# A change to a kernel

A Trainium2 kernel in raw Bass. Each change is traced through the code before it is run; then its result is given, and at the end why.

## The inputs

From the reference program:

~~~python
kernel_name = 'mk_xattn_seq_d1_seqx_r2_879c67'
_drawn_inputs = setup_inputs
def setup_inputs(seed: int=0):
    np.random.seed(seed)
    _w = jnp.asarray
    def _rec_inputs():
        import jax
        import jax.numpy as jnp
        _rk = jax.random.key(seed)
        x = 7.22e-05 + 1 * jax.random.normal(jax.random.fold_in(_rk, 1), (32, 256, 1024), jnp.float32)
        _lenS = 256 - jax.random.randint(jax.random.fold_in(_rk, 7), (32,), 0, max(1, 256 // 4) + 1, jnp.int32)
        _lenS2 = 256 - jax.random.randint(jax.random.fold_in(_rk, 8), (32,), 0, max(1, 256 // 4) + 1, jnp.int32)
        _ctx_2048P = jax.random.normal(jax.random.fold_in(_rk, 11), (32, 16, 1024), jnp.float32)
        _ctx_2048c = jax.random.dirichlet(jax.random.fold_in(_rk, 511), 0.3 * jnp.ones((16,), jnp.float32), (32, 256))
        _ctx_2048t = jnp.einsum('bsk,bkd->bsd', _ctx_2048c, _ctx_2048P)
        _ctx_2048t = _ctx_2048t * jax.lax.rsqrt(jnp.mean(jnp.square(_ctx_2048t)) + 1e-12) * 0.953939
        ctx_2048 = 4.13588e-05 + 0.999923 * (_ctx_2048t + 0.3 * jax.random.normal(jax.random.fold_in(_rk, 611), (32, 256, 1024), jnp.float32))
        return (x, ctx_2048)
    x, ctx_2048 = _rec_inputs()
    def _L0_xattn_setup():
        import jax, jax.numpy as jnp
        import numpy as np
        B, C, N = (8, 256, 1024)
        key = jax.random.key(seed)
        ks = jax.random.split(key, 7)
        s = 1.0 / np.sqrt(C)
        return {'x': jax.random.normal(ks[0], (B, C, N), dtype=jnp.float32), 'y': jax.random.normal(ks[1], (B, C, N), dtype=jnp.float32), 'w_qk': jax.random.normal(ks[2], (C, C), dtype=jnp.float32) * s, 'w_v': jax.random.normal(ks[3], (C, C), dtype=jnp.float32) * s, 'b_v': jax.random.normal(ks[4], (C,), dtype=jnp.float32) * s, 'w_t': jax.random.normal(ks[5], (C, C), dtype=jnp.float32) * s, 'b_t': jax.random.normal(ks[6], (C,), dtype=jnp.float32) * s}
    _L0_xattn_all = _L0_xattn_setup()
    _L0_xattn_in = {k: v for k, v in _L0_xattn_all.items() if k in ('w_qk', 'w_v', 'b_v', 'w_t', 'b_t')}
    del _L0_xattn_all
    return {'x': x, 'ctx_2048': ctx_2048, 'L0_xattn_w_qk': _L0_xattn_in['w_qk'], 'L0_xattn_w_v': _L0_xattn_in['w_v'], 'L0_xattn_b_v': _L0_xattn_in['b_v'], 'L0_xattn_w_t': _L0_xattn_in['w_t'], 'L0_xattn_b_t': _L0_xattn_in['b_t']}
def setup_inputs(seed=0):
    import zlib
    import numpy as np
    out = dict(_drawn_inputs(seed))
    spreads = {}
    factors = {}
    for name, (base, spread) in spreads.items():
        noise = np.random.default_rng([zlib.crc32(name.encode()), seed]).standard_normal(out[name].shape)
        drawn = base * np.exp(spread * noise) if base else spread * noise
        out[name] = jnp.asarray(drawn.astype(out[name].dtype))
    for name, factor in factors.items():
        out[name] = (out[name] * factor).astype(out[name].dtype)
    return out
~~~

## The kernel

This version passes the check below. Parts that the changes do not touch are left out, as marked.

~~~python
import concourse.bass as bass
from concourse import mybir
from concourse.alu_op_type import AluOpType as ALU
from contextlib import ExitStack
FP32 = mybir.dt.float32
FP32R = mybir.dt.float32r
ACT = mybir.ActivationFunctionType
AX = mybir.AxisListType
P = 128
Q = 32
BANK = 512
EPS = 1e-07
BIG = 3.0e38
WARM = 4
DMA = 16
Y_A11, Y_A12, Y_A22, Y_S1, Y_S2, Y_S3, Y_S4 = range(7)
B_11, B_N22, B_N21, B_T1, B_T2N, B_T4, B_T3 = range(7)
EV_S1, EV_U2, EV_U3, EV_S5 = range(4)
T_1, T_2N, T_4, T_3 = range(4)
def xattn_kernel(nc: bass.Bass, x: bass.AP, y: bass.AP, w_qk: bass.AP, w_v: bass.AP, b_v: bass.AP,
                 w_t_T: bass.AP, b_t: bass.AP, out: bass.AP):
    B, C, N = x.shape
    KT = C // P
    NT = N // P
    NP = NT // 2
    NH = N // BANK
# ... lines 27 to 32 left out
    with ctx:
        def sb(name, shape, dt=FP32):
            return ctx.enter_context(nc.sbuf_tensor(name, shape, dt))
        def sem(name):
            return ctx.enter_context(nc.semaphore(name))
        g_hi, g_lo = sb("g_hi", [P, KT, C], FP32R), sb("g_lo", [P, KT, C], FP32R)
        wtT_hi, wtT_lo = sb("wtT_hi", [P, KT, C], FP32R), sb("wtT_lo", [P, KT, C], FP32R)
        x_sb = [sb(f"x_sb{i}", [P, KT, N]) for i in range(2)]
        x_hi = [sb(f"x_hi{i}", [P, KT, N], FP32R) for i in range(2)]
        x_lo = [sb(f"x_lo{i}", [P, KT, N], FP32R) for i in range(2)]
        y_raw = sb("y_raw", [P, 8, BANK])
        y_hi, y_lo = sb("y_hi", [P, 7, BANK], FP32R), sb("y_lo", [P, 7, BANK], FP32R)
        gx_hi, gx_lo = sb("gx_hi", [P, 7, BANK], FP32R), sb("gx_lo", [P, 7, BANK], FP32R)
        neg_b11 = sb("neg_b11", [P, BANK])
        ev = sb("ev", [P, 4, BANK])
        t_raw = ev
# ... lines 49 to 52 left out
        colsum = sb("colsum", [P, N])
        turn_buf = sb("turn_buf", [P, N])
        res = sb("res", [P, KT, N])
        sb("gap_hnT", [P, 112])
        hnT_hi, hnT_lo = sb("hnT_hi", [P, KT, C], FP32R), sb("hnT_lo", [P, KT, C], FP32R)
        bv_sb, bt_sb = sb("bv_sb", [P, KT]), sb("bt_sb", [P, KT])
        eps_wb, bias, neg_bias = sb("eps_wb", [P, KT]), sb("bias", [P, KT]), sb("neg_bias", [P, KT])
# ... lines 60 to 63 left out
        wqk_sb = res[:, 0, 0:KT * C].rearrange("p (k c) -> p k c", k=KT)
        wv_sb = res[:, 0, KT * C:2 * KT * C].rearrange("p (k c) -> p k c", k=KT)
        wtT_sb = res[:, 1, 0:KT * C].rearrange("p (k c) -> p k c", k=KT)
        pv = ctx.enter_context(nc.psum_tensor("pv", [P, KT, N], FP32))
        row_a = ctx.enter_context(nc.psum_tensor("row_a", [P, N], FP32))
        row_b = ctx.enter_context(nc.psum_tensor("row_b", [P, N], FP32))
        left, right = slice(0, BANK), slice(BANK, N)
        bank_a, bank_e = row_a[:, left], row_a[:, right]
        bank_c, bank_b = row_b[:, left], row_b[:, right]
        wqk_in, weights_in, y_in = sem("wqk_in"), sem("weights_in"), sem("y_in")
        x_in = [sem(f"x_in{kt}") for kt in range(KT)]
        out_stored = [sem(f"out_stored{mt}") for mt in range(KT)]
        zeros_made, eps_made = sem("zeros_made"), sem("eps_made")
        setup_mm, setup_dve = sem("setup_mm"), sem("setup_dve")
        setup_y, g_split, t_lo_first = sem("setup_y"), sem("g_split"), sem("t_lo_first")
        a_hi_done, a_lo_done = sem("a_hi_done"), sem("a_lo_done")
        wtT_hi_done, wtT_lo_done, bias_in = sem("wtT_hi_done"), sem("wtT_lo_done"), sem("bias_in")
        g_done, z_done = sem("g_done"), sem("z_done")
        b_done, e_done, row_a_done, row_b_done = sem("b_done"), sem("e_done"), sem("row_a_done"), sem("row_b_done")
        pv_done, w_done = sem("pv_done"), sem("w_done")
        x_hi_done, y_hi_done, x_biased = sem("x_hi_done"), sem("y_hi_done"), sem("x_biased")
        neg_b11_made, gx_hi_done, t_hi_done = sem("neg_b11_made"), sem("gx_hi_done"), sem("t_hi_done")
        b_copied, e_copied = sem("b_copied"), sem("e_copied")
        exp_done, p_hi_done, z_hi_done = sem("exp_done"), sem("p_hi_done"), sem("z_hi_done")
        gx_lo_done, t_made = sem("gx_lo_done"), sem("t_made")
        max_done, inv_done = sem("max_done"), sem("inv_done")
        p_lo_done, z_lo_done, acc_done = sem("p_lo_done"), sem("z_lo_done"), sem("acc_done")
        turned, s_parted, s_gathered = sem("turned"), sem("s_parted"), sem("s_gathered")
        s_summed, s_inverted, s_shared = sem("s_summed"), sem("s_inverted"), sem("s_shared")
        s_spread = sem("s_spread")
# ... lines 94 to 104 stand in the diff
            with eng.Fori(0, (B - 4) // 2) as i:
                middle(2 * i + 2, 0)
                middle(2 * i + 3, 1)
            middle(B - 2, 0)
            last(B - 1)
        @block.sync
        def _(sp):
            def load_x(b, par, kt):
                sp.dma_start(x_sb[par][:, kt, :], x_dram[b][:, kt, :]).then_inc(x_in[kt], DMA)
            def load_y(b):
                sp.dma_start(y_raw[:, 0, :], y_dram[b][:, 0, BANK:N]).then_inc(y_in, DMA)
                sp.dma_start(y_raw[:, 2:4, :], y_dram[b][:, 1, :].rearrange("p (h n) -> p h n", h=NH)
                             ).then_inc(y_in, DMA)
                sp.dma_start(y_raw[:, 1, :], y_dram[b][:, 0, 0:BANK]).then_inc(y_in, DMA)
            def store(b, mt):
                sp.wait_ge(out_ready, KT * b + mt + 1)
                sp.dma_start(out_dram[b][:, mt, :], res[:, mt, :]).then_inc(out_stored[mt], DMA)
            def batch(b, par, first=False, last=False):
# ... lines 123 to 126 left out
                for t in range(KT):
                    if not first:
                        store(b - 1, t)
                    if not last:
                        load_x(b + 1, 1 - par, t)
            sp.dma_start(wqk_sb, by_channel(w_qk)).then_inc(wqk_in, DMA)
# ... lines 133 to 135 left out
            sp.dma_start(wtT_sb, by_channel(w_t_T)).then_inc(weights_in, DMA)
            sp.dma_start(wv_sb, by_channel(w_v)).then_inc(weights_in, DMA)
            with nc.allow_non_contiguous_dma(reason="256 biases, once"):
                sp.dma_start(bv_sb[:, :], b_v.rearrange("(k p) -> p k", p=P)).then_inc(bias_in, DMA)
                sp.dma_start(bt_sb[:, :], b_t.rearrange("(k p) -> p k", p=P)).then_inc(bias_in, DMA)
            run_batches(sp, lambda b: batch(b, 0, first=True), lambda b: batch(b, 1), batch,
                        lambda b: batch(b, 1, last=True))
            for q, mt, cols in ((3, 1, right), (0, 0, left), (2, 1, slice(0, C))):
                sp.wait_ge(last_out[q], 1)
                sp.dma_start(out_dram[B - 1][:, mt, cols], res[:, mt, cols]).then_inc(out_stored[mt], DMA)
            sp.wait_ge(out_stored[0], DMA * B)
            sp.wait_ge(out_stored[1], DMA * (B + 1))
            sp.wait_ge(last_stored, 2 * DMA)
        @block.gpsimd
        def _(pool):
            def x_low(b, par, kt):
                pool.wait_ge(x_hi_done, KT * b + kt + 1)
                nc.gpsimd.tensor_tensor(x_lo[par][:, kt, :], x_sb[par][:, kt, :],
                                        x_hi[par][:, kt, :].bitcast(FP32), ALU.subtract).then_inc(x_lo_done, 1)
            def y_sums(b):
                pool.wait_ge(y_in, 3 * DMA * (b + 1))
                nc.gpsimd.tensor_tensor(y_raw[:, 4, :], y_raw[:, 0, :], y_raw[:, 3, :], ALU.add).then_inc(summed, 1)
                nc.gpsimd.tensor_tensor(y_raw[:, 6, :], y_raw[:, 0, :], y_raw[:, 1, :], ALU.add).then_inc(summed, 1)
                pool.wait_ge(summed, 4 * b + 1)
                nc.gpsimd.tensor_tensor(y_raw[:, 5, :], y_raw[:, 4, :], y_raw[:, 1, :], ALU.add).then_inc(summed, 1)
                pool.wait_ge(summed, 4 * b + 3)
                nc.gpsimd.tensor_tensor(y_raw[:, 7, :], y_raw[:, 5, :], y_raw[:, 2, :], ALU.add).then_inc(summed, 1)
            def y_low(b, t, sums=False):
                of, cols = 3 if sums else 0, slice(t * P, (t + 1) * P)
                pool.wait_ge(y_hi_done, NP * b + t + 1)
                nc.gpsimd.tensor_tensor(y_lo[:, of:, cols], y_raw[:, 1 + of:8, cols], y_hi[:, of:, cols].bitcast(FP32),
                                        ALU.subtract).then_inc(y_lo_done, 1)
            def t_three(b):
                pool.wait_ge(t_made, 3 * b + 2)
                nc.gpsimd.tensor_tensor(t_raw[:, T_3, :], neg_b11[:, :], t_raw[:, T_2N, :],
                                        ALU.subtract).then_inc(t3_made, 1)
            def t_low(b, h, tiles=1):
                pool.wait_ge(t_hi_done, 2 * b + h + 1)
                nc.gpsimd.tensor_tensor(gx_lo[:, 3 + 2 * h:5 + 2 * h, :], t_raw[:, 2 * h:2 * h + 2, :],
                                        gx_hi[:, 3 + 2 * h:5 + 2 * h, :].bitcast(FP32),
                                        ALU.subtract).then_inc(t_lo_done, tiles)
            def batch(b, par, last=False):
                if not last:
                    y_sums(b + 1)
                    y_low(b + 1, 0)
                    for kt in range(KT):
                        x_low(b + 1, 1 - par, kt)
# ... lines 183 to 192 left out
            nc.gpsimd.tensor_tensor(y_lo[:, 0:3, 0:P], y_raw[:, 1:4, 0:P], y_hi[:, 0:3, 0:P].bitcast(FP32),
                                    ALU.subtract).then_inc(a_lo_done, 1)
            nc.gpsimd.tensor_tensor(y_raw[:, 7, :], y_raw[:, 5, :], y_raw[:, 2, :], ALU.add).then_inc(summed, 4)
# ... lines 196 to 200 left out
            pool.wait_ge(wtT_hi_done, 1)
            nc.gpsimd.tensor_tensor(wtT_lo[:, :, :], wtT_sb, wtT_hi[:, :, :].bitcast(FP32),
                                    ALU.subtract).then_inc(wtT_lo_done, 1)
            run_batches(pool, lambda b: batch(b, 0), lambda b: batch(b, 1), batch,
                        lambda b: batch(b, 1, last=True))
            for r in range(2):
                pool.wait_ge(last_scaled, r + 1)
# ... lines 208 to 213 stand in the diff
        @block.scalar
        def _(act):
            def x_high(b, par, kt, early=False):
                act.wait_ge(x_in[kt], DMA * (b + 1))
                if not early:
                    act.wait_ge(w_done, KT * (b - 1))
                nc.scalar.activation(x_hi[par][:, kt, :], x_sb[par][:, kt, :], ACT.Copy).then_inc(x_hi_done, 1)
            def x_bias(b, par, kt):
# ... lines 222 to 227 stand in the diff
                if not first:
                    act.wait_ge(row_b_done, NP * (b - 1) + t + 1)
                nc.scalar.activation(y_hi[:, of:, cols], y_raw[:, 1 + of:8, cols], ACT.Copy).then_inc(y_hi_done, 1)
            def gx_high(b, first=False):
                act.wait_ge(g_done, 4 * b + 1)
                if not first:
                    act.wait_ge(t3_made, b)
                nc.scalar.activation(neg_b11[:, :], row_b[:, left], ACT.Copy, scale=-1.0).then_inc(neg_b11_made, 1)
                nc.scalar.activation(gx_hi[:, B_11, :], row_b[:, left], ACT.Copy).then_inc(gx_hi_done, 1)
# ... lines 237 to 239 left out
                nc.scalar.activation(gx_hi[:, B_N22, :], row_a[:, left], ACT.Copy, scale=-1.0).then_inc(gx_hi_done, 1)
                act.wait_ge(g_done, 4 * b + 4)
                nc.scalar.activation(gx_hi[:, B_N21, :], row_a[:, right], ACT.Copy, scale=-1.0).then_inc(gx_hi_done, 1)
            def t_high(b, h):
# ... lines 244 to 246 left out
                nc.scalar.activation(gx_hi[:, 3 + 2 * h:5 + 2 * h, :], t_raw[:, 2 * h:2 * h + 2, :],
                                     ACT.Copy).then_inc(t_hi_done, 1)
            def z_high(b, h, first=False):
                act.wait_ge(z_done, 2 * b + h + 1)
                src = pv[:, h, :] if first else (row_b, row_a)[h][:, :]
                nc.scalar.activation(z_hi[:, h * NP:(h + 1) * NP, :],
                                     src.rearrange("p (t o) -> p t o", t=NP), ACT.Copy).then_inc(z_hi_done, 1)
            def copy_b(b, t, n, to, scale):
                act.wait_ge(b_done, 3 * (NP * b + t) + n + 1)
                nc.scalar.activation(ev[:, to, :], bank_b, ACT.Copy, scale=scale).then_inc(b_copied, 1)
# ... lines 257 to 259 left out
            def exponent(b, t, r):
                j = 2 * t + r
                act.wait_ge(max_done, NT * b + j + 1)
                nc.scalar.activation(p_sb[r][:, :], p_sb[r][:, :], ACT.Exp, scale=-1.0,
                                     bias=neg_max[:, j:j + 1], accum_out=row_sum[:, j:j + 1]).then_inc(exp_done, 1)
# ... lines 265 to 276 left out
            def pair(b, par, t, first=False, second=False, last=False):
                if t == 0 and first:
                    act.wait_ge(t_lo_first, 1)
# ... lines 280 to 282 left out
                if t == 0 and first:
                    nc.scalar.activation(wtT_hi[:, :, :], wtT_sb, ACT.Copy).then_inc(wtT_hi_done, 1)
# ... lines 285 to 305 left out
                if t >= 2 and not last:
                    x_high(b + 1, 1 - par, t - 2, early=first)
                copy_b(b, t, 2, EV_U3, 1.0)
                if t == 0 and first:
                    y_high(0, 3, first=True)
                if t == 2 and first:
                    y_high(1, 0)
# ... lines 313 to 318 stand in the diff
                    p_high(b, t, 0, first)
                if t == 2 and not last and not first:
                    y_high(b + 1, 1)
                if t == NP - 1 and last:
                    p_scaled(b, t, 0)
                if t == NP - 1:
# ... lines 325 to 327 left out
            def batch(b, par, first=False, last=False):
                for t in range(NP):
                    pair(b, par, t, first, last=last)
                if not last:
# ... lines 332 to 334 left out
                    if first:
                        act.wait_ge(setup_dve, 5)
# ... lines 337 to 343 left out
            act.wait_ge(y_in, 3 * DMA)
            nc.scalar.activation(y_hi[:, 0:3, 0:P], y_raw[:, 1:4, 0:P], ACT.Copy).then_inc(a_hi_done, 1)
            gx_high(0, first=True)
            y_high(0, 0, first=True, sums=True)
            t_high(0, 0)
            y_high(0, 1, first=True)
            t_high(0, 1)
# ... lines 351 to 360 stand in the diff
        @block.vector
        def _(dve):
            setup_steps = [0]
            def setup(ins):
                setup_steps[0] += 1
                ins.then_inc(setup_dve, 1)
                dve.wait_ge(setup_dve, setup_steps[0])
            def b_low(b, k, of, src, sign):
                dve.wait_ge(gx_hi_done, 3 * b + k + 1)
                hi = gx_hi[:, of, :].bitcast(FP32)
                if sign > 0:
                    nc.vector.tensor_tensor(gx_lo[:, of, :], src, hi, ALU.subtract).then_inc(gx_lo_done, 1)
                else:
# ... lines 374 to 380 stand in the diff
                setup(nc.vector.scalar_tensor_tensor(out=hnT_lo[:, :, :], in0=h_ps, scalar=-1.0,
                                                     in1=hnT_hi[:, :, :].bitcast(FP32), op0=ALU.mult,
                                                     op1=ALU.subtract))
            def gx_parts(b, first=False):
                b_low(b, 0, B_11, row_b[:, left], 1)
                dve.wait_ge(neg_b11_made, b + 1)
                dve.wait_ge(g_done, 4 * b + 2)
                nc.vector.tensor_tensor(t_raw[:, T_1, :], row_b[:, right], neg_b11[:, :],
                                        ALU.add).then_inc(t_made, 1)
                dve.wait_ge(t_made, 3 * b + 1)
                dve.wait_ge(gx_hi_done, 3 * b + 2)
                nc.vector.tensor_tensor(t_raw[:, T_2N, :], t_raw[:, T_1, :], row_a[:, left],
# ... lines 393 to 411 stand in the diff
                src = (row_b, row_a)[h][:, :] if b > 0 else pv[:, h, :]
                nc.vector.tensor_tensor(z_lo[:, rows, :], src.rearrange("p (t o) -> p t o", t=NP),
                                        z_hi[:, rows, :].bitcast(FP32), ALU.subtract).then_inc(z_lo_done, 1)
            def energy_out(b, t, r):
                j = 2 * t + r
                if r == 0:
# ... lines 418 to 426 left out
                nc.vector.tensor_tensor_reduce(out=p_sb[r][:, :], in0=(row_a, row_b)[r][:, :],
                                               in1=ev[:, 2 * r:2 * r + 2, :].rearrange("p k n -> p (k n)"),
                                               scale=1.0, scalar=BIG, op0=ALU.add, op1=ALU.min,
# ... lines 430 to 434 left out
            def column_sum(b, t, r):
# ... lines 436 to 438 left out
                if j == 0:
                    nc.vector.tensor_scalar(colsum[:, :], p_sb[r][:, :], inv, None, ALU.mult).then_inc(acc_done, 1)
                else:
                    dve.wait_ge(acc_done, NT * b + j)
                    nc.vector.scalar_tensor_tensor(out=colsum[:, :], in0=p_sb[r][:, :], scalar=inv,
                                                   in1=colsum[:, :], op0=ALU.mult,
                                                   op1=ALU.add).then_inc(acc_done, 1)
            def p_low(b, t, r):
                j = 2 * t + r
                dve.wait_ge(p_hi_done, NT * b + j + 1)
                nc.vector.scalar_tensor_tensor(out=p_lo[r][:, :], in0=p_sb[r][:, :], scalar=row_inv[:, j:j + 1],
                                               in1=p_hi[r][:, :].bitcast(FP32), op0=ALU.mult,
                                               op1=ALU.subtract).then_inc(p_lo_done, 1)
            def move(to, of):
                return nc.vector.tensor_reduce(to, of.rearrange("p (t a) -> p t a", a=1), AX.X, ALU.add)
            def turn(b):
                dve.wait_ge(acc_done, NT * (b + 1))
                nc.vector.transpose(turn_buf[:, :].rearrange("p (t q) -> p t q", q=Q),
                                    colsum[:, :].rearrange("p (t q) -> p t q", q=Q)).then_inc(turned, 1)
                dve.wait_ge(turned, b + 1)
                nc.vector.tensor_reduce(s_part[:, 0, :], turn_buf[:, :].rearrange("p (t q) -> p t q", q=Q), AX.X,
                                        ALU.add).then_inc(s_parted, 1)
# ... lines 461 to 463 left out
            def col_inverse(b):
                dve.wait_ge(s_gathered, (P // Q - 1) * (b + 1))
                nc.vector.tensor_reduce(s_sum[0:Q, :], s_part[0:Q, :, :].rearrange("p q t -> p t q"), AX.X,
                                        ALU.add).then_inc(s_summed, 1)
# ... lines 468 to 473 left out
                nc.vector.transpose(turn_buf[:, :].rearrange("p (t q) -> p t q", q=Q),
                                    s_inv[:, :].rearrange("p (t a) -> p t a", a=1)
                                    .to_broadcast([P, N // Q, Q])).then_inc(s_spread, 1)
            def scale(b, mt):
                dve.wait_ge(s_spread, b + 1)
                dve.wait_ge(pv_done, NT * (b + 1))
                nc.vector.scalar_tensor_tensor(out=pv[:, mt, :], in0=pv[:, mt, :], scalar=eps_wb[:, mt:mt + 1],
                                               in1=turn_buf[:, :], op0=ALU.add,
                                               op1=ALU.mult).then_inc(scaled, 1)
            def finish(b, mt):
                dve.wait_ge(w_done, KT * b + mt + 1)
                dve.wait_ge(x_biased, KT * b + mt + 1)
                if b > 0:
                    dve.wait_ge(out_stored[mt], DMA * b)
# ... lines 488 to 509 stand in the diff
                if t == 0 and b == 0:
                    z_low(0, 0)
                row_inverse(b, t, 0)
                column_sum(b, t, 0)
                if t == 0 and b > 0:
                    finish(b - 1, 0)
# ... lines 516 to 519 left out
                if b == B - 1 and t == NP - 1:
# ... lines 521 to 523 left out
                if b < B - 1 or t < NP - 1:
                    p_low(b, t, 0)
                    p_low(b, t, 1)
            def batch(b):
                for t in range(NP):
                    pair(b, t)
                if b == B - 1:
# ... lines 531 to 540 left out
            for ct in range(KT):
                g_ps = pv[:, 0, ct * BANK:ct * BANK + C]
# ... lines 543 to 545 left out
                nc.vector.tensor_tensor(g_lo[:, ct, :], g_ps, g_hi[:, ct, :].bitcast(FP32),
                                        ALU.subtract).then_inc(g_split, 1)
            dve.wait_ge(x_hi_done, KT)
            nc.vector.tensor_tensor(x_lo[0][:, KT - 1, :], x_sb[0][:, KT - 1, :],
                                    x_hi[0][:, KT - 1, :].bitcast(FP32), ALU.subtract).then_inc(x_lo_done, 1)
            dve.wait_ge(y_in, 3 * DMA)
            nc.vector.tensor_tensor(y_raw[:, 4, :], y_raw[:, 0, :], y_raw[:, 3, :], ALU.add).then_inc(setup_y, 1)
            nc.vector.tensor_tensor(y_raw[:, 6, :], y_raw[:, 0, :], y_raw[:, 1, :], ALU.add).then_inc(setup_y, 1)
# ... lines 554 to 559 stand in the diff
            setup(nc.vector.tensor_scalar(eps_wb[:, :], wb_ps, EPS, None, ALU.mult))
# ... lines 561 to 578 stand in the diff
                return slice(h * BANK, (h + 1) * BANK)
            def rows_of(tile):
                return slice(tile * P, (tile + 1) * P)
            def product(dst, t, ya, gb, start):
                for n, (a, g) in enumerate(((y_hi, gx_hi), (y_hi, gx_lo), (y_lo, gx_hi))):
                    last = nc.tensor.matmul(dst, a[:, ya, rows_of(t)], g[:, gb, :], start=start and n == 0,
                                            stop=n == 2, skip_group_check=not start)
                return last
            def p1(b, t, first=False):
# ... lines 588 to 591 left out
                if t == 0:
                    pe.wait_ge(gx_lo_done, 3 * b + 1)
# ... lines 594 to 608 left out
            def p5(b, t, first=False):
                if t == 0 and first:
                    pe.wait_ge(t_lo_first, 1)
# ... lines 612 to 614 left out
            def p3(b, t):
                if t == 0:
                    pe.wait_ge(gx_lo_done, 3 * b + 3)
                pe.wait_ge(e_copied, NP * b + t + 1)
                return product(bank_e, t, Y_S4, B_N22, False)
            def p2(b, t):
                return product(bank_a, t, Y_A12, B_N21, True)
            def p4(b, t):
                product(bank_c, t, Y_A22, B_T4, True).then_inc(row_b_done, 1)
            g_blocks = ((0, 0, bank_c), (0, 1, bank_b), (1, 1, bank_a), (1, 0, bank_e))
            def g_block(par, k):
                half, h, dst = g_blocks[k]
                for kt in range(KT):
                    for n, (g, v) in enumerate(((g_hi, x_hi), (g_lo, x_hi), (g_hi, x_lo))):
# ... lines 629 to 646 stand in the diff
                for kt in of:
                    for n, (w, v) in enumerate(((wtT_hi, x_hi), (wtT_lo, x_hi), (wtT_hi, x_lo))):
                        last = nc.tensor.matmul(to, w[:, kt, rows_of(mt)], v[par][:, kt, cols_of(h)],
                                                start=(apart is not None and kt + n == 0),
                                                stop=(kt == KT - 1 and n == 2), skip_group_check=apart is None)
                return last
            def w_half(b, par, k):
                mt, h = k // NH, k % NH
                if k == 0:
                    pe.wait_ge(wtT_lo_done, 1)
                if h == 0:
                    pe.wait_ge(scaled, KT * b + mt + 1)
                last = w_block(par, mt, h)
                if h == NH - 1:
                    last.then_inc(w_done, 1)
            def pv_pass(b, t, r, n, first=False):
# ... lines 663 to 666 left out
                for mt in range(KT):
                    if t + r + n == 0 and first:
                        pe.wait_ge(z_lo_done, mt + 1)
                    elif t + r + n == 0:
                        pe.wait_ge(out_ready, KT * (b - 1) + mt + 1)
                    for h in range(NH):
                        whole = t < NP - 1 or r + n < 3 or mt + h < 2
                        for cols in (cols_of(h),) if whole else (slice(BANK, BANK + C), slice(BANK + C, N)):
                            last = nc.tensor.matmul(pv[:, mt, cols], z[:, j, rows_of(mt)], p[r][:, cols],
                                                    start=(t + r + n == 0),
                                                    stop=(t == NP - 1 and r == 1 and n == 2 and
                                                          cols.stop == (h + 1) * BANK))
                if n == 2:
                    last.then_inc(pv_done, 1)
            def very_first_pair():
                pe.wait_ge(t_made, 1)
                p1(0, 0, first=True)
# ... lines 684 to 710 stand in the diff
                p6(b, 0)
                p5(b, 0)
                p2(b, 0)
                p7(b, 0)
                p3(b, 0).then_inc(row_a_done, 1)
                p4(b, 0)
                for k in range(1, KT * NH):
                    w_half(b - 1, 1 - par, k)
# ... lines 719 to 734 left out
            def batch(b, par, first=False, last=False):
                if first:
                    very_first_pair()
                else:
                    first_pair(b, par)
                for t in range(1, NP):
                    next_pair(b, t, first)
                if not last:
                    pe.wait_ge(x_lo_done, KT * (b + 2))
# ... lines 744 to 746 left out
                if last:
# ... lines 748 to 751 left out
                    pe.wait_ge(max_done, NT * B)
                    for r in range(2):
# ... lines 754 to 756 left out
                        for mt in range(KT):
# ... lines 758 to 760 left out
                            if r == 1:
                                last_mm.then_inc(last_pv, 1)
                else:
# ... lines 764 to 766 left out
                    pe.wait_ge(gx_lo_done, 3 * (b + 2))
                    z_half(1 - par, 0)
                    z_half(1 - par, 1)
            pe.wait_ge(zeros_made, 1)
            for _ in range(WARM):
                nc.tensor.matmul(pv[:, 1, BANK:BANK + C], zeros[:, 0:P], zeros[:, :], start=True, stop=True)
            pe.wait_ge(wqk_in, DMA)
            for ct in range(KT):
                for kt in range(KT):
                    last = nc.tensor.matmul(pv[:, 0, ct * BANK:ct * BANK + C], wqk_sb[:, kt, rows_of(ct)],
                                            wqk_sb[:, kt, :], start=(kt == 0), stop=(kt == KT - 1))
                last.then_inc(setup_mm, 1)
            for kt in range(KT):
                pe.wait_ge(x_hi_done, kt + 1)
                for n, g in enumerate((g_hi, g_lo)):
                    pe.wait_ge(g_split, 2 * kt + n + 1)
                    for half, h, dst in g_blocks:
                        nc.tensor.matmul(dst, g[:, kt, rows_of(half)], x_hi[0][:, kt, cols_of(h)],
                                         start=(kt == 0 and n == 0), stop=False)
            pe.wait_ge(x_lo_done, KT)
            for half, h, dst in g_blocks:
                for kt in range(KT):
                    last = nc.tensor.matmul(dst, g_hi[:, kt, rows_of(half)], x_lo[0][:, kt, cols_of(h)],
                                            start=False, stop=(kt == KT - 1))
                last.then_inc(g_done, 1)
            pe.wait_ge(weights_in, 2 * DMA)
            for ct in range(KT):
                for kt in range(KT):
                    last = nc.tensor.matmul(pv[:, 0, KT * C + ct * C:KT * C + (ct + 1) * C], wv_sb[:, kt, rows_of(ct)],
                                            wtT_sb[:, kt, :], start=(kt == 0), stop=(kt == KT - 1))
            last.then_inc(setup_mm, 1)
# ... lines 798 to 806 stand in the diff
    from concourse.bass_utils import run_bass_kernel_spmd
    nc = bacc.Bacc("TRN2", target_bir_lowering=False, num_devices=1)
    given = {
        "x": x, "y": ctx_2048, "w_qk": L0_xattn_w_qk, "w_v": L0_xattn_w_v, "b_v": L0_xattn_b_v,
        "w_t_T": np.asarray(L0_xattn_w_t).T, "b_t": L0_xattn_b_t,
    }
# ... lines 813 to 821 left out
~~~

## The check

Each version is built for the chip and then run in the instruction-level simulator with its race detector on. The run must end, and the outputs must be finite and agree with the reference within bounds. A version can fail by a data race, a semaphore race, a deadlock, NaN or inf, wrong values, a read of memory that it has not written, or a refusal by the build. The simulator fills memory that was never written with NaN and refuses most reads of bytes that still belong to an earlier tile. The race detector takes semaphore waits and drains, with what follows from them, as order. Queue order serves between TensorE's matmuls and transposes, except in the row-tile case below; on another engine it does not order a compute instruction's write after an earlier compute instruction's read, whatever the distance. It also counts as data races, when nothing orders them, two engines on one PSUM bank and 32-partition quadrant, reads included; two matmuls from different row tiles of one tiling mode into one bank and quadrant; and two Pool instructions in which different Q7 cores both read or both write the same 16 partitions, the cores being counted from each operand's start partition. A wait on an engine's compute instruction covers its earlier compute instructions. Most reads of SBUF or PSUM bytes last written under another tensor's name are refused, padding included.

## Change 1, to the kernel above

~~~diff
--- before.py
+++ after.py
@@ -94,11 +94,14 @@
         scaled, out_ready = sem("scaled"), sem("out_ready")
         last_scaled, last_low, last_pv = sem("last_scaled"), sem("last_low"), sem("last_pv")
         w_apart, apart_added, last_bent = sem("w_apart"), sem("apart_added"), sem("last_bent")
+        apart_raised, apart_scaled = sem("apart_raised"), sem("apart_scaled")
         last_stored = sem("last_stored")
         last_out = [sem(f"last_out{q}") for q in range(4)]
         x_lo_done, y_lo_done = sem("x_lo_done"), sem("y_lo_done")
         summed, t3_made, t_lo_done = sem("summed"), sem("t3_made"), sem("t_lo_done")
         block = ctx.enter_context(nc.Block())
+        last_parts = ((0, left, pv[:, 0, left]), (0, right, pv[:, 0, right]),
+                      (1, slice(0, C), pv[:, 1, 0:C]), (1, slice(C, BANK), bank_a[:, 0:C]))
         def run_batches(eng, first, second, middle, last):
             first(0)
             second(1)
@@ -208,6 +211,9 @@
                 pool.wait_ge(p_hi_done, NT * B - 1 + r)
                 nc.gpsimd.tensor_tensor(p_lo[r][:, :], p_sb[r][:, :], p_hi[r][:, :].bitcast(FP32),
                                         ALU.subtract).then_inc(last_low, 1)
+            pool.wait_ge(apart_raised, 1)
+            nc.gpsimd.tensor_tensor(colsum[:, left], colsum[:, left], turn_buf[:, right],
+                                    ALU.mult).then_inc(apart_scaled, 1)
             pool.wait_ge(last_bent, 1)
             nc.gpsimd.tensor_tensor(res[:, 0, left], res[:, 0, left], x_sb[1][:, 0, left],
                                     ALU.add).then_inc(last_out[0], 1)
@@ -222,6 +228,10 @@
                 act.wait_ge(x_lo_done, KT * b + kt + 1)
                 nc.scalar.activation(x_sb[par][:, kt, :], x_sb[par][:, kt, :], ACT.Identity,
                                      bias=bias[:, kt:kt + 1]).then_inc(x_biased, 1)
+            def x_bias_last():
+                act.wait_ge(x_lo_done, KT * (B - 1) + 1)
+                nc.scalar.activation(x_sb[1][:, 0, right], x_sb[1][:, 0, right], ACT.Identity,
+                                     bias=bias[:, 0:1]).then_inc(x_biased, 1)
             def y_high(b, t, first=False, sums=False):
                 of, cols = 3 if sums else 0, slice(t * P, (t + 1) * P)
                 act.wait_ge(summed, 4 * (b + 1))
@@ -313,6 +323,8 @@
                     y_high(1, 1)
                 if t < 2 and not first and (t == 1 or not last):
                     x_bias(b, par, t)
+                if t == 0 and last:
+                    x_bias_last()
                 exponent(b, t, 0)
                 exponent(b, t, 1)
                 if t > 0 or not first:
@@ -351,10 +363,12 @@
             run_batches(act, lambda b: batch(b, 0, first=True), lambda b: batch(b, 1), batch,
                         lambda b: batch(b, 1, last=True))
             act.wait_ge(out_stored[0], DMA * (B - 1))
-            for h in range(NH):
-                cols = slice(h * BANK, (h + 1) * BANK)
-                act.wait_ge(w_done, KT * (B - 1) + h + 1)
-                nc.scalar.activation(res[:, 0, cols], pv[:, 0, cols], ACT.Relu, bias=bias[:, 0:1]).then_inc(last_bent, 1)
+            act.wait_ge(last_pv, 2)
+            act.wait_ge(s_spread, B)
+            nc.scalar.activation(colsum[:, left], pv[:, 1, right], ACT.Identity,
+                                 bias=eps_wb[:, 1:2]).then_inc(apart_raised, 1)
+            act.wait_ge(w_done, KT * (B - 1) + 1)
+            nc.scalar.activation(res[:, 0, left], pv[:, 0, left], ACT.Relu, bias=bias[:, 0:1]).then_inc(last_bent, 1)
             for q, n, mt, cols in ((1, 1, 0, right), (2, 2, 1, slice(C, BANK))):
                 act.wait_ge(last_out[q], n)
                 act.dma_start(out_dram[B - 1][:, mt, cols], res[:, mt, cols]).then_inc(last_stored, DMA)
@@ -374,7 +388,7 @@
                     nc.vector.scalar_tensor_tensor(out=gx_lo[:, of, :], in0=src, scalar=-1.0, in1=hi, op0=ALU.mult,
                                                    op1=ALU.subtract).then_inc(gx_lo_done, 1)
             h_ps = pv[:, 0, KT * C:2 * KT * C].rearrange("p (k c) -> p k c", k=KT)
-            wb_ps = pv[:, 1, N - KT:N]
+            wb_ps = pv[:, 1, 0:KT]
             def split_hnT():
                 dve.wait_ge(setup_mm, KT + 1)
                 setup(nc.vector.tensor_scalar(hnT_hi[:, :, :], h_ps, -1.0, None, ALU.mult))
@@ -393,19 +407,13 @@
                                         ALU.subtract).then_inc(t_made, 1)
                 if first:
                     split_hnT()
-                else:
-                    b_low(b, 1, B_N22, row_a[:, left], -1)
+                b_low(b, 1, B_N22, row_a[:, left], -1)
                 dve.wait_ge(t_made, 3 * b + 2)
                 dve.wait_ge(gx_hi_done, 3 * b + 3)
                 nc.vector.scalar_tensor_tensor(out=t_raw[:, T_4, :], in0=row_a[:, right], scalar=-1.0,
                                                in1=t_raw[:, T_2N, :], op0=ALU.mult,
                                                op1=ALU.subtract).then_inc(t_made, 1)
                 b_low(b, 2, B_N21, row_a[:, right], -1)
-                if first:
-                    dve.wait_ge(t_hi_done, 1)
-                    nc.vector.tensor_tensor(gx_lo[:, 3:5, :], t_raw[:, 0:2, :], gx_hi[:, 3:5, :].bitcast(FP32),
-                                            ALU.subtract).then_inc(t_lo_first, 1)
-                    b_low(b, 1, B_N22, row_a[:, left], -1)
             def z_low(b, h):
                 dve.wait_ge(z_hi_done, 2 * b + h + 1)
                 rows = slice(h * NP, (h + 1) * NP)
@@ -488,22 +496,21 @@
                 nc.vector.scalar_tensor_tensor(out=res[:, mt, :], in0=pv[:, mt, :], scalar=neg_bias[:, mt:mt + 1],
                                                in1=x_sb[b % 2][:, mt, :], op0=ALU.max,
                                                op1=ALU.add).then_inc(out_ready, 1)
-            def scale_quarter(b, q):
-                mt, cols = q // NH, slice(q % NH * BANK, (q % NH + 1) * BANK)
+            def scale_part(b, mt, cols, to):
                 dve.wait_ge(s_spread, b + 1)
                 dve.wait_ge(last_pv, mt + 1)
-                nc.vector.scalar_tensor_tensor(out=pv[:, mt, cols] if q < 3 else colsum[:, left], in0=pv[:, mt, cols],
-                                               scalar=eps_wb[:, mt:mt + 1], in1=turn_buf[:, cols], op0=ALU.add,
-                                               op1=ALU.mult).then_inc(scaled, 1)
+                nc.vector.scalar_tensor_tensor(out=to, in0=pv[:, mt, cols], scalar=eps_wb[:, mt:mt + 1],
+                                               in1=turn_buf[:, cols], op0=ALU.add, op1=ALU.mult).then_inc(scaled, 1)
             def add_apart(b):
                 dve.wait_ge(w_apart, 1)
-                dve.wait_ge(scaled, KT * b + 4)
+                dve.wait_ge(apart_scaled, 1)
                 nc.vector.tensor_tensor(bank_c, bank_c, colsum[:, left], ALU.add).then_inc(apart_added, 1)
-            def finish_part(b, src, cols, done):
-                dve.wait_ge(x_biased, KT * b + 1)
-                dve.wait_ge(out_stored[1], DMA * b)
-                nc.vector.scalar_tensor_tensor(out=res[:, 1, cols], in0=src, scalar=neg_bias[:, 1:2],
-                                               in1=x_sb[b % 2][:, 1, cols], op0=ALU.max, op1=ALU.add).then_inc(done, 1)
+            def finish_part(b, mt, src, cols, done):
+                dve.wait_ge(x_biased, KT * b + mt + 1)
+                dve.wait_ge(out_stored[mt], DMA * b)
+                nc.vector.scalar_tensor_tensor(out=res[:, mt, cols], in0=src, scalar=neg_bias[:, mt:mt + 1],
+                                               in1=x_sb[b % 2][:, mt, cols], op0=ALU.max,
+                                               op1=ALU.add).then_inc(done, 1)
             def pair(b, t):
                 energy_out(b, t, 0)
                 energy_out(b, t, 1)
@@ -554,6 +561,9 @@
             dve.wait_ge(setup_y, 1)
             nc.vector.tensor_tensor(y_raw[:, 5, :], y_raw[:, 4, :], y_raw[:, 1, :], ALU.add).then_inc(setup_y, 1)
             gx_parts(0, first=True)
+            dve.wait_ge(t_hi_done, 1)
+            nc.vector.tensor_tensor(gx_lo[:, 3:5, :], t_raw[:, 0:2, :], gx_hi[:, 3:5, :].bitcast(FP32),
+                                    ALU.subtract).then_inc(t_lo_first, 1)
             dve.wait_ge(setup_mm, KT + 2)
             setup(nc.vector.tensor_tensor(bias[:, :], bt_sb[:, :], wb_ps, ALU.subtract))
             setup(nc.vector.tensor_scalar(neg_bias[:, :], bias[:, :], -1.0, None, ALU.mult))
@@ -561,18 +571,17 @@
             dve.wait_ge(eps_made, 1)
             for b in range(B):
                 batch(b)
-            for q in range(KT * NH):
-                scale_quarter(B - 1, q)
+            for mt, cols, to in last_parts:
+                scale_part(B - 1, mt, cols, to)
             add_apart(B - 1)
             dve.wait_ge(apart_added, 1)
-            finish_part(B - 1, bank_c, right, last_out[3])
-            dve.wait_ge(last_bent, 2)
-            nc.vector.tensor_tensor(res[:, 0, right], res[:, 0, right], x_sb[1][:, 0, right],
-                                    ALU.add).then_inc(last_out[1], 1)
-            dve.wait_ge(w_done, KT * (B - 1) + 3)
+            finish_part(B - 1, 1, bank_c, right, last_out[3])
+            dve.wait_ge(w_done, KT * (B - 1) + 2)
+            finish_part(B - 1, 0, pv[:, 0, right], right, last_out[1])
             for h in range(NH):
-                cols = slice(h * C, (h + 1) * C)
-                finish_part(B - 1, pv[:, 1, cols], cols, last_out[2])
+                mt, cols, src = last_parts[NH + h]
+                dve.wait_ge(w_done, KT * (B - 1) + 3 + h)
+                finish_part(B - 1, mt, src, cols, last_out[2])
         @block.tensor
         def _(pe):
             def cols_of(h):
@@ -629,18 +638,14 @@
                         last = nc.tensor.matmul(dst, g[:, kt, rows_of(half)], v[par][:, kt, cols_of(h)],
                                                 start=(kt == 0 and n == 0), stop=(kt == KT - 1 and n == 2))
                 last.then_inc(g_done, 1)
-            def z_tile(par, h, i, dst):
-                for kt in range(KT):
-                    for n, (v, w) in enumerate(((x_hi, hnT_hi), (x_lo, hnT_hi), (x_hi, hnT_lo))):
-                        if par + h + i + kt == 0 and n == 2:
-                            pe.wait_ge(setup_dve, 2)
-                        last = nc.tensor.matmul(dst[:, i * C:(i + 1) * C], v[par][:, kt, rows_of(h * NP + i)],
-                                                w[:, kt, :], start=(kt == 0 and n == 0),
-                                                stop=(kt == KT - 1 and n == 2))
-                return last
-            def z_half(par, h):
+            def z_half(par, h, first=False):
+                dst = pv[:, h, :] if first else (row_b, row_a)[h][:, :]
                 for i in range(NP):
-                    last = z_tile(par, h, i, (row_b, row_a)[h][:, :])
+                    for kt in range(KT):
+                        for n, (v, w) in enumerate(((x_hi, hnT_hi), (x_hi, hnT_lo), (x_lo, hnT_hi))):
+                            last = nc.tensor.matmul(dst[:, i * C:(i + 1) * C], v[par][:, kt, rows_of(h * NP + i)],
+                                                    w[:, kt, :], start=(kt == 0 and n == 0),
+                                                    stop=(kt == KT - 1 and n == 2))
                 last.then_inc(z_done, 1)
             def w_block(par, mt, h, apart=None, of=range(KT)):
                 to = pv[:, mt, cols_of(h)] if apart is None else apart
@@ -684,27 +689,21 @@
                 pe.wait_ge(bias_in, 2 * DMA)
                 for mt in range(KT):
                     for kt in range(KT):
-                        last = nc.tensor.matmul(pv[:, 1, N - KT + mt:N - KT + mt + 1], wtT_sb[:, kt, rows_of(mt)],
-                                                bv_sb[:, kt:kt + 1], start=(kt == 0), stop=(kt == KT - 1))
+                        last = nc.tensor.matmul(pv[:, 1, mt:mt + 1], wtT_sb[:, kt, rows_of(mt)], bv_sb[:, kt:kt + 1],
+                                                start=(kt == 0), stop=(kt == KT - 1))
                 last.then_inc(setup_mm, 1)
-                pe.wait_ge(setup_dve, 1)
-                for i in range(NP):
-                    last = z_tile(0, 0, i, pv[:, 0, :])
-                last.then_inc(z_done, 1)
-                pe.wait_ge(gx_lo_done, 2)
+                pe.wait_ge(setup_dve, 2)
+                z_half(0, 0, first=True)
+                pe.wait_ge(gx_lo_done, 3)
                 pe.wait_ge(y_lo_done, 1)
                 p5(0, 0, first=True)
                 p6(0, 0, first=True)
-                pe.wait_ge(gx_lo_done, 3)
                 p2(0, 0)
-                z_tile(0, 1, 0, pv[:, 1, :])
                 p7(0, 0)
                 p3(0, 0).then_inc(row_a_done, 1)
                 p4(0, 0)
                 pe.wait_ge(setup_dve, 5)
-                for i in range(1, NP):
-                    last = z_tile(0, 1, i, pv[:, 1, :])
-                last.then_inc(z_done, 1)
+                z_half(0, 1, first=True)
             def first_pair(b, par):
                 p1(b, 0)
                 w_half(b - 1, 1 - par, 0)
@@ -798,9 +797,13 @@
             run_batches(pe, lambda b: batch(b, 0, first=True), lambda b: batch(b, 1), batch,
                         lambda b: batch(b, 1, last=True))
             w_block(1, 1, 1, apart=bank_c, of=(1,)).then_inc(w_apart, 1)
-            for q in range(3):
-                pe.wait_ge(scaled, KT * (B - 1) + q + 1)
-                w_block(1, q // NH, q % NH).then_inc(w_done, 1)
+            for i, (mt, cols, dst) in enumerate(last_parts):
+                pe.wait_ge(scaled, KT * (B - 1) + i + 1)
+                for kt in range(KT):
+                    for n, (w, v) in enumerate(((wtT_hi, x_hi), (wtT_lo, x_hi), (wtT_hi, x_lo))):
+                        last = nc.tensor.matmul(dst, w[:, kt, rows_of(mt)], v[1][:, kt, cols], start=False,
+                                                stop=(kt == KT - 1 and n == 2), skip_group_check=True)
+                last.then_inc(w_done, 1)
 def kernel(x, ctx_2048, L0_xattn_w_qk, L0_xattn_w_v, L0_xattn_b_v, L0_xattn_w_t, L0_xattn_b_t):
     import numpy as np
     import concourse.bacc as bacc
~~~

### Trace

1. Hunks in order.
- Semaphores `apart_raised` and `apart_scaled` are added, with `last_parts`: (mt 0, left, pv[:,0,left]), (0, right, pv[:,0,right]), (1, 0:256, pv[:,1,0:256]), (1, 256:512, bank_a[:,0:256]).
- Pool: an in-place multiply of colsum left by turn_buf right.
- Scalar: `x_bias_last` on x_sb[1][:,0,right], called at t 0 of the last batch. The tail now raises pv[:,1,right] into colsum left and does the Relu on the left half only.
- Vector: `wb_ps` moves to pv[:,1,0:2]. The B_N22 low part moves earlier in the first batch, and the t low part moves after `gx_parts`. `scale_quarter` becomes `scale_part`, `add_apart` waits on another semaphore, and `finish_part` takes mt.
- Tensor: `z_tile` is folded into `z_half`, the first pair is reordered, and the tail loops over `last_parts`.

2. Bank map. pv is [128, 2, 1024] fp32, 8 KiB per partition, which is four banks. Call them pv0 (mt 0 left), pv1 (mt 0 right), pv2 (mt 1, columns 0:512) and pv3 (mt 1 right). bank_a is the first bank of row_a and bank_c the first of row_b. Parts 2 and 3 of `last_parts` both take their scale input from pv2: columns 0:256 and 256:512.

3. New `wb_ps`. PE writes pv[:,1,0:2] in pv2, where the earlier place was in pv3. Can z_half(0, 1) overwrite it before it is read? It goes after `pe.wait_ge(setup_dve, 5)`. The five increments are two in `split_hnT`, then bias, neg_bias and eps_wb, the last reader of `wb_ps`. That closes it. The warm matmuls write pv3 from the same queue.

4. First pair, for deadlock. DVE goes b_low 0, T_1, T_2N, `split_hnT` (needs setup_mm 3, which PE gives before this pair), b_low 1 (needs gx_hi_done 2), T_4, b_low 2 (needs gx_hi_done 3, then gx_lo_done is 3). Then comes t_hi_done 1, given by scalar `t_high(0, 0)` after `gx_high`, and then setup_mm 4. PE needs t_made 1, gx_lo_done 1 for p1 and bias_in, and gives setup_mm 4; next it needs setup_dve 2 and gx_lo_done 3, and `p5` needs t_lo_first. No wait on DVE needs a later PE step. p2 overwrites bank_a after gx_lo_done 3, so after b_low 1 read `row_a[:, left]`. No cycle shows in the printed lines; the head of `t_high` is left out.

5. z_half. The order n = hi·hi, hi·lo, lo·hi needs hnT_lo at the second product. `pe.wait_ge(setup_dve, 2)` comes before it, and that is the count after hnT_lo. With h = 0 it writes pv0 and pv1, where h_ps lies; its two readers are those same two setup steps. Closed.

6. `x_bias_last`. With B = 32 it waits for x_lo_done ≥ 63, the low split of kt 0, before overwriting x_sb[1][:,0,right]. It raises x_biased to 63, and x_bias at t 1 raises it to 64. `finish_part` for mt 0 waits for 63 and for mt 1 waits for 64. The left half stays unbiased, which suits Relu(pv + bias) + x on Pool; the right half uses max(pv, -bias) + (x + bias). The values agree.

7. Apart path. Scalar waits for last_pv 2 and s_spread 32, reads pv3, adds eps_wb[:,1] and writes colsum left. Colsum's last reader on DVE is `turn`, before s_spread. Pool waits for apart_raised and multiplies by turn_buf right, which was written before s_spread. `add_apart` waits for apart_scaled and for w_apart. Operands are SBUF on Pool, so legal there. (pv + eps) × inverse is the former formula. No other engine is given pv3 in the tail. Ordered.

8. Part 3 writes bank_a from DVE and then matmuls with `start=False` add to it. Are the bits set? `p2` returns `product(bank_a, t, Y_A12, B_N21, True)`, 512 columns over 128 partitions, so the bits of bank_a are set. By the Trainium skill's page on PSUM, a matmul without first_mm adds to engine-written data where the bit is set. The energy reads of row_a are past, since PE's last batch waits for `max_done, NT * B`. The values hold.

9. Tail between DVE and PE, with scaled at 62 before it. DVE runs:
- part 0: reads and writes pv0, scaled 63;
- part 1: pv1, scaled 64;
- part 2: pv[:,1,0:256] in pv2, scaled 65;
- part 3: reads `in0=pv[:, mt, cols]` = pv[:,1,256:512], also pv2, writes bank_a, scaled 66.

PE waits for `scaled, KT * (B - 1) + i + 1`: 63, 64, 65, 66, and writes pv0, pv1, pv[:,1,0:256] (pv2) and bank_a.

10. Is PE's i = 2 ordered after DVE's part 3 read? PE's wait is for 65, which part 2's completion meets. Part 3 comes next on DVE and its completion makes 66. PE has no other wait between the loop head and these matmuls, and i = 0 and 1 wait only for 63 and 64. In the other direction, part 3 waits for s_spread and `last_pv, mt + 1`, both met before. So a DVE read of pv2 columns 256:512 and PE writes of pv2 columns 0:256, on all four quadrants, have no order. The columns are disjoint, but the PSUM page says a different address in the same bank and quadrant still collides, and the check counts such a pair as a data race.

11. Could time part them? Twelve 512-column matmuls stand before i = 2, while DVE needs one short instruction. That makes an actual overlap unlikely, but it is not a semaphore order. The former tail had one whole bank per quarter, so a wait for q + 1 sufficed; now two parts share pv2.

12. Remaining tail. `finish_part` for mt 0 right waits for w_done 64 and reads pv1. Part 2's finish waits for 65 and reads pv2, while PE may write bank_a: other bank. Part 3's finish waits for 66. Scalar's Relu reads pv0 after w_done 63. last_out[2] reaches 2, which the scalar queue's store waits for; last_out[1] reaches 1, as needed. These are ordered.

13. Weighing. The numbers, bits and counts follow through to a right result, and no deadlock shows. The fault is the unordered pair on bank pv2: `scale_part` for part 3 reading, and the matmuls of part 2 writing after a wait for 65. The detector should report it whatever the timing. The forecast is a data race through a PSUM bank conflict; the doubt is whether the detector wants actual overlap.

Verdict before the run: it fails with a data race (chance of passing: 12 in 100).

### Result

The version failed with a data race.

~~~text
PsumBankConflict: PSUM bank conflict (core 0): PE WRITE(pv) and the earlier DVE READ(pv) both use PSUM bank 2, partitions 0-31, and nothing orders them: the earlier instruction is DVE instruction #2029 and engine PE is only synchronized with DVE instructions through #2028.
Prior Instruction I-6117 : DVE TensorScalarPtr wait:S[last_pv]>=2 out=[dt.float32@row_a_set:[[1024, 128], [1, 256]]] in=[dt.float32@pv_set+1280:[[2048, 128], [1, 256]], dt.float32@eps_wb_set+1:[[2, 128], [1, 1]], dt.float32@turn_buf_set+256:[[1024, 128], [1, 256]]] op0=AluOpType.add reverse0=False op1=AluOpType.mult reverse1=False apply_transpose=False is_tensor_scalar_addr=False is_scalar_tensor_tensor=True is_tensor_tensor_scan=False negate_second_output=False  update:S[scaled]++1
Current Instruction I-8279 :  PE Matmult wait:S[scaled]>=65 out=[dt.float32@pv_set+1024:[[2048, 128], [1, 256]]] in=[dt.float32r@x_hi1_set:[[2048, 128], [1, 256]], dt.float32r@wtT_hi_set+128:[[512, 128], [1, 128]]] start_tensor_calc=False stop_tensor_calc=False tile_size=(128, 128) tile_position=(0, 0) 
~~~

## Trying a fix

Step 10 found it: DVE #2029 is part 3's read of `pv` at +1280, and PE's I-8279 writes +1024 after `S[scaled]>=65`, part 2's count, which covers DVE only through #2028. Both use bank 2; the write needs count 66.

~~~diff
--- before.py
+++ after.py
@@ -799,5 +799,5 @@
             w_block(1, 1, 1, apart=bank_c, of=(1,)).then_inc(w_apart, 1)
             for i, (mt, cols, dst) in enumerate(last_parts):
-                pe.wait_ge(scaled, KT * (B - 1) + i + 1)
+                pe.wait_ge(scaled, KT * (B - 1) + (i + 1 if i < NH else 2 * NH))
                 for kt in range(KT):
                     for n, (w, v) in enumerate(((wtT_hi, x_hi), (wtT_lo, x_hi), (wtT_hi, x_lo))):
~~~

With NH = 2 the waits become 63, 64, 66 and 66, so part 3's read precedes both matmul groups of mt 1. DVE raises `scaled` to 66 before any wait on `w_done`, so no deadlock arises, and no more increments are needed. The later reads of bank 2 wait for `w_done` 65, after which PE writes only `bank_a`. What remains is a fault that the first report hid in the tail or in left-out lines. Chance of passing: 89 in 100.

The patched version passed the check.

The pass confirms that count 66 supplies the missing order and that no further fault is reported; the patched version was not run on a chip. The patch cures the fault. It gives up the overlap of part 2's matmuls with part 3 on DVE, an overlap that the shared bank forbids. "before any wait on `w_done`" holds for the tail only, since `finish` waits on `w_done` before the tail. The printed tail shows no other place to mend.

## Why change 1 failed

The check's rule decides the case: two engines on one PSUM bank and quadrant need an order between them, reads included, even where their columns are disjoint. The old tail gave each quarter its own bank, which made a wait for q + 1 enough.

The PSUM page says that disjoint columns of one bank still collide, with error 1004 and wrong data. Twelve matmuls precede i = 2, so an overlap on a chip is likely rare; not run.

The trace in hindsight. The forecast of a data race was right. Steps 9 and 10 decided it, and both hold. The doubt in step 13, whether the detector wants actual overlap, is settled: it reports the missing order. Step 4 leaned on the unprinted head of `t_high`, and step 6's count of 62 earlier `x_biased` increments on left-out lines for the first batch. Step 8's claim that bank_a's bits are set fits the patched version, whose printed loop keeps `start=False` on `dst` and which passed.

To carry over. When a tail that used one PSUM bank per piece is re-cut so that two pieces share a bank, recheck the order between the engines: each access needs an order, one way or the other, with every access by another engine to that bank in a shared quadrant, not only with those to its own columns.
